# First full version of the fused transformer layer (causal attention plus low-rank FFN, sandwich norms) in raw Bass, pipelined across batches with hand-written semaphores

A Trainium2 kernel in raw Bass, reviewed for correctness before it was run.

## The reference

~~~python
import numpy as np
import jax
import jax.numpy as jnp
def _softmax(x, axis=-1):
    return jax.nn.softmax(x, axis=axis)
def _gelu(x):
    return jax.nn.gelu(x, approximate=True)
def _silu(x):
    return jax.nn.silu(x)
def _sigmoid(x):
    return jax.nn.sigmoid(x)
def _layernorm(x, axis=-1, eps=1e-05):
    m = jnp.mean(x, axis=axis, keepdims=True)
    v = jnp.var(x, axis=axis, keepdims=True)
    return (x - m) / jnp.sqrt(v + eps)
def _scatter_add(tgt, idx, src, axis=0):
    return tgt.at[idx].add(src)
def _segment_sum(src, seg, n):
    return jax.ops.segment_sum(src, seg, n)
kernel_name = 'mk_sandwich_d1_jaxref_r4_0dc602'
def setup_inputs(seed: int=0):
    np.random.seed(seed)
    _w = jnp.asarray
    def _L0_attn_setup():
        import jax, jax.numpy as jnp
        import numpy as np
        D_MODEL = 256
        NUM_HEADS = 16
        D_K = D_MODEL // NUM_HEADS
        B, S = (4, 512)
        key = jax.random.key(seed)
        k1, k2, k3 = jax.random.split(key, 3)
        x = jax.random.normal(k1, (B, S, D_MODEL), dtype=jnp.float32)
        w_qkv = jax.random.normal(k2, (3, NUM_HEADS, D_K, D_MODEL), dtype=jnp.float32) / np.sqrt(D_MODEL)
        w_o = jax.random.normal(k3, (D_MODEL, D_MODEL), dtype=jnp.float32) / np.sqrt(D_MODEL)
        return {'x': x, 'w_qkv': w_qkv, 'w_o': w_o}
    _L0_attn_in = _L0_attn_setup()
    def _L0_ffn_setup():
        import jax, jax.numpy as jnp
        import numpy as np
        D_MODEL, D_FF, RANK = (256, 1024, 64)
        B, S = (4, 1024)
        key = jax.random.key(seed)
        ks = jax.random.split(key, 7)
        return {'x': jax.random.normal(ks[0], (B, S, D_MODEL), dtype=jnp.float32), 'U1': jax.random.normal(ks[1], (D_MODEL, RANK), dtype=jnp.float32) * 0.02, 'V1': jax.random.normal(ks[2], (RANK, D_FF), dtype=jnp.float32) * 0.02, 'b1': jnp.zeros((D_FF,), dtype=jnp.float32), 'U2': jax.random.normal(ks[3], (D_FF, RANK), dtype=jnp.float32) * 0.02, 'V2': jax.random.normal(ks[4], (RANK, D_MODEL), dtype=jnp.float32) * 0.02, 'b2': jnp.zeros((D_MODEL,), dtype=jnp.float32)}
    _L0_ffn_in = _L0_ffn_setup()
    _d = {'L0_attn_x': _L0_attn_in['x'], 'L0_attn_w_qkv': _L0_attn_in['w_qkv'], 'L0_attn_w_o': _L0_attn_in['w_o'], 'L0_ffn_U1': _L0_ffn_in['U1'], 'L0_ffn_V1': _L0_ffn_in['V1'], 'L0_ffn_b1': _L0_ffn_in['b1'], 'L0_ffn_U2': _L0_ffn_in['U2'], 'L0_ffn_V2': _L0_ffn_in['V2'], 'L0_ffn_b2': _L0_ffn_in['b2']}
    _x0 = _d['L0_attn_x']
    _d['L0_attn_x'] = jax.random.normal(jax.random.fold_in(jax.random.key(seed), 1), (8, 1024, 256), dtype=_x0.dtype)
    del _x0
    return _d
def reference(L0_attn_x, L0_attn_w_qkv, L0_attn_w_o, L0_ffn_U1, L0_ffn_V1, L0_ffn_b1, L0_ffn_U2, L0_ffn_V2, L0_ffn_b2):
    def _L0_attn_ref(x, w_qkv, w_o):
        import jax, jax.numpy as jnp
        import numpy as np
        D_MODEL = 256
        NUM_HEADS = 16
        D_K = D_MODEL // NUM_HEADS
        B, S = (4, 512)
        seq_len = x.shape[-2]
        d_k = w_qkv.shape[-2]
        qkv = jnp.einsum('bsm,qhkm->qbhsk', x, w_qkv)
        Q, K, V = (qkv[0], qkv[1], qkv[2])
        scores = jnp.einsum('bhsk,bhtk->bhst', Q, K) / jnp.sqrt(jnp.asarray(d_k, x.dtype))
        causal = jnp.tril(jnp.ones((seq_len, seq_len), dtype=bool))
        scores = jnp.where(causal, scores, -jnp.inf)
        probs = jax.nn.softmax(scores, axis=-1)
        attn = jnp.einsum('bhst,bhtk->bhsk', probs, V)
        b, h, s, k = attn.shape
        attn_cat = jnp.transpose(attn, (0, 2, 1, 3)).reshape(b, s, h * k)
        return jnp.einsum('bsd,md->bsm', attn_cat, w_o)
    def _L0_ffn_ref(x, U1, V1, b1, U2, V2, b2):
        import jax, jax.numpy as jnp
        import numpy as np
        D_MODEL, D_FF, RANK = (256, 1024, 64)
        B, S = (4, 1024)
        P = jnp.einsum('bsd,dr->bsr', x, U1)
        H = jax.nn.gelu(jnp.einsum('bsr,rf->bsf', P, V1) + b1)
        Q = jnp.einsum('bsf,fr->bsr', H, U2)
        return jnp.einsum('bsr,rd->bsd', Q, V2) + b2
    x = L0_attn_x
    x = x + _layernorm(_L0_attn_ref(_layernorm(x, axis=-1), L0_attn_w_qkv, L0_attn_w_o), axis=-1)
    x = x + _layernorm(_L0_ffn_ref(_layernorm(x, axis=-1), L0_ffn_U1, L0_ffn_V1, L0_ffn_b1, L0_ffn_U2, L0_ffn_V2, L0_ffn_b2), axis=-1)
    return x
_drawn_inputs = setup_inputs
def setup_inputs(seed=0):
    import zlib
    import numpy as np
    out = dict(_drawn_inputs(seed))
    spreads = {'L0_ffn_b1': (0.0, 0.1), 'L0_ffn_b2': (0.0, 0.1)}
    factors = {'L0_ffn_U1': 3.59, 'L0_ffn_V1': 3.605}
    for name, (base, spread) in spreads.items():
        noise = np.random.default_rng([zlib.crc32(name.encode()), seed]).standard_normal(out[name].shape)
        drawn = base * np.exp(spread * noise) if base else spread * noise
        out[name] = jnp.asarray(drawn.astype(out[name].dtype))
    for name, factor in factors.items():
        out[name] = (out[name] * factor).astype(out[name].dtype)
    return out
~~~

## The kernel

A first version; none has passed the check yet.

The kernel computes the whole layer one batch element at a time. While the attention of batch b runs, PE gaps take the output projection and FFN of batch b-1, the norm and Q/K projection of batch b+1, and the row maxima of the next head group. Q and K are split into float32r high and low parts and stacked to 48 contraction rows. Two more rows carry the negated row maximum, so the exponential reads scores that are already shifted. Every engine has its own program, ordered by counting semaphores that are cleared at the start of each block.

~~~python
from contextlib import ExitStack
import concourse.bass as bass
from concourse import mybir
F32 = mybir.dt.float32
F32R = mybir.dt.float32r
BF16 = mybir.dt.bfloat16
ALU = mybir.AluOpType
ACT = mybir.ActivationFunctionType
P = 128
DK = 16
QUAD = 4
CH = 512
EPS = 1e-5
NEG = -3.0e38
STACK = 3 * DK
RING = 3
def build(nc, x, w_qkv_t, w_o_t, u1, v1, b1_t, u2, v2, b2, ident_in, out):
    B, S, D = x.shape
    H = D // DK
    RANK = u1.shape[1]
    FF = v1.shape[1]
    NT = S // P
    NC = S // CH
    TC = CH // P
    KD = D // P
    NF = FF // P
    NQ = H // QUAD
    HT = P // DK
    VW = DK + 1
    STEPS = [(c, kt) for c in range(NC) for kt in range(TC * (c + 1))]
    NS = len(STEPS)
    TOTAL = NQ * NS
    def width(k):
        c, kt = STEPS[k]
        first = max(c * CH, kt * P)
        return first, (c + 1) * CH - first
    def diagonal(k):
        c, kt = STEPS[k]
        return kt >= TC * c
    def diagonals(s):
        return sum(diagonal(t % NS) for t in range(s))
    UNITS = [(i, j) for i in range(NT) for j in range(QUAD)]
    SPREAD = 9
    _cols = [width(k)[1] for k in range(SPREAD)]
    _all = sum(i + 1 for i, j in UNITS)
    UNITS_AT, _n, _done = [], 0, 0
    for k in range(SPREAD):
        goal = _all * sum(_cols[:k + 1]) / sum(_cols)
        here = []
        while _n < len(UNITS) and (_done < goal - 0.5 or k == SPREAD - 1):
            here.append(UNITS[_n])
            _done += UNITS[_n][0] + 1
            _n += 1
        UNITS_AT.append(here)
    UNITS_AT += [[] for _ in range(NS - SPREAD)]
    NU = len(UNITS)
    ctx = ExitStack()
    def sb(name, shape, dt=F32):
        return ctx.enter_context(nc.sbuf_tensor(name, shape, dt))
    sems = []
    def sem(name):
        s = ctx.enter_context(nc.semaphore(name))
        sems.append(s)
        return s
    with ctx:
        wqkv = sb("wqkv", [P, KD, 3 * D])
        wo = sb("wo", [P, KD, D])
        u1s = sb("u1s", [P, KD, RANK])
        v1s = sb("v1s", [RANK, FF])
        b1s = sb("b1s", [P, NF])
        u2s = sb("u2s", [P, NF, RANK])
        v2s = sb("v2s", [2 * RANK, D])
        b2s = sb("b2s", [P, D])
        ident = sb("ident", [P, P])
        mask = sb("mask", [P, S], BF16)
        mhalf = sb("mhalf", [P, NT])
        xin = sb("xin", [P, NT, D])
        xnT = sb("xnT", [P, KD, S])
        parts = sb("parts", [P, 2, 2, S], F32R)
        qst = sb("qst", [P, NQ, 2, S], F32R)
        kst = sb("kst", [P, NQ, 2, S], F32R)
        vaug = sb("vaug", [P, NT, H * VW + DK])
        prob = sb("prob", [P, RING, QUAD, CH])
        junk = sb("junk", [P, S], BF16)
        rmax = sb("rmax", [P, QUAD * NT])
        mrow = sb("mrow", [QUAD * NT, 2, P], F32R)
        oacc = sb("oacc", [P, 2, CH])
        rden = sb("rden", [P, TC, QUAD])
        att = sb("att", [P, NT, D])
        xres = sb("xres", [P, NT, D])
        y = sb("y", [P, NT, D])
        x2T = sb("x2T", [P, KD, CH])
        lowT = sb("lowT", [RANK, CH])
        hid = sb("hid", [P, NF, CH])
        attT = hid[:, :, :].rearrange("p f n -> p (f n)")[:, 0:KD * S].rearrange("p (k n) -> p k n", k=KD)
        backT = sb("backT", [2 * RANK, CH])
        bst = sb("bst", [P, 4, TC, 6])
        mv = sb("mv", [P, 4, TC, 2])
        rstd = sb("rstd", [P, 4, TC])
        ps_max = ctx.enter_context(nc.psum_tensor("ps_max", [P, 2, S], F32))
        ps_st = ctx.enter_context(nc.psum_tensor("ps_st", [P, 2, CH], F32))
        ps_pv = ctx.enter_context(nc.psum_tensor("ps_pv", [P, CH], F32))
        ps_side = ctx.enter_context(nc.psum_tensor("ps_side", [P, CH], F32))
        w_loaded = sem("w_loaded")
        consts_set = sem("consts_set")
        xin_loaded = sem("xin_loaded")
        xres_loaded = sem("xres_loaded")
        max_full = sem("max_full")
        max_read = sem("max_read")
        st_full = sem("st_full")
        exp_done = sem("exp_done")
        masked = sem("masked")
        pv_done = sem("pv_done")
        acc_read = sem("acc_read")
        side_full = sem("side_full")
        side_free = sem("side_free")
        high_done = sem("high_done")
        gelu_done = sem("gelu_done")
        stats_done = [sem(f"stats_done{n}") for n in range(4)]
        norm_done = [sem(f"norm_done{n}") for n in range(4)]
        dve_step = sem("dve_step")
        pool_step = sem("pool_step")
        stacked = [sem(f"stacked{g}") for g in range(NQ)]
        mrow_set = sem("mrow_set")
        stored = sem("stored")
        x_b = x.rearrange("b (t p) d -> b p t d", p=P)
        out_b = out.rearrange("b (t p) d -> b p t d", p=P)
        STACK_DMAS = QUAD * 6
        def way_in(tile, later=()):
            return [("qk", tile, which, c) for which in range(2) for c in range(NC)]
        def schedule(prev, nxt):
            at = [[] for _ in range(TOTAL + 2)]
            at[0] += [("v", 0), ("v", 1)]
            at[3] += [("v", 2)]
            at[4] += [("v", 3)]
            for g in range(NQ):
                if g < NQ - 1 or nxt:
                    at[NS * g + SPREAD] += [("m", g)]
                at[NS * g + 6] += [("o", g, 0)]
                at[min(NS * (g + 1) + 1, TOTAL)] += [("o", g, 1)]
            if prev:
                at[1] += [("attT", 0, 0), ("attT", 0, 1)]
                at[2] += [("attT", 1, 0), ("attT", 1, 1)]
                for w in range(4):
                    at[4 + w] += [("wo", w)]
                slot = 12
                for c in range(NC):
                    for job in ffn(c):
                        at[slot] += [job]
                        slot += 1
            if nxt:
                for n, job in enumerate([("xT", c, kt) for c in range(NC) for kt in range(KD)]):
                    at[8 + n] += [job]
                for n, job in enumerate(way_in(0)):
                    at[12 + n] += [job]
                for n, job in enumerate(way_in(1)):
                    at[27 + 2 * n] += [job]
            return at
        def ffn(c):
            return ([("x2T", c, kt) for kt in range(KD)] + [("low", c)]
                    + [("hid", c, f) for f in range(NF)] + [("back", c), ("res", c, 0), ("res", c, 1)])
        def stats_at(prev, nxt):
            t = []
            if nxt:
                t += [(3, 0, 0), (5, 0, 1)]
            if prev:
                t += [(6, 1, 0), (8, 1, 1), (9, 2, 0), (10, 2, 1), (26, 3, 0), (40, 3, 1)]
            return sorted(t)
        def norms_at(prev, nxt):
            t = []
            if nxt:
                t += [(4, 0, 0), (6, 0, 1)]
            if prev:
                t += [(7, 1, 0), (8, 1, 1), (10, 2, 0), (11, 2, 1), (27, 3, 0), (41, 3, 1)]
            return sorted(t)
        def number(at):
            return {job: n for n, job in enumerate(j for jobs in at for j in jobs)}
        def block(b, prev, main, nxt, at, stats, norms, units_at):
            place = number(at)
            last = len(at)
            def m_jobs_before(n):
                return sum(1 for j in list(place)[:n] if j[0] == "m")
            def pe_program(pe):
                unit = 0
                def scores_for_max(g, i, j):
                    nonlocal unit
                    if unit >= 2:
                        pe.wait_ge(max_read, unit - 1)
                    r, p = 64 * (j % 2), j // 2
                    keys = (i + 1) * P
                    for k0 in range(0, keys, CH):
                        k1 = min(k0 + CH, keys)
                        mm = nc.tensor.matmul(ps_max[:, unit % 2, k0:k1], qst[r:r + STACK, g, p, i * P:(i + 1) * P],
                                              kst[r:r + STACK, g, p, k0:k1], start=True, stop=True)
                    mm.then_inc(max_full, 1)
                    unit += 1
                def scores(s, j):
                    g, k = divmod(s, NS)
                    c, kt = STEPS[k]
                    q0, n = width(k)
                    u = QUAD * s + j
                    if u >= 2:
                        pe.wait_ge(exp_done, u - 1)
                    r, p = 64 * (j % 2), j // 2
                    nc.tensor.matmul(ps_st[:, u % 2, 0:n], kst[r:r + STACK + 2, g, p, kt * P:(kt + 1) * P],
                                     qst[r:r + STACK + 2, g, p, q0:q0 + n], start=True, stop=True).then_inc(st_full, 1)
                def times_v(s):
                    g, k = divmod(s, NS)
                    c, kt = STEPS[k]
                    q0, n = width(k)
                    pe.wait_ge(exp_done, QUAD * (s + 1))
                    if diagonal(k):
                        pe.wait_ge(masked, diagonals(s + 1))
                    if kt == 0 and NC * g + c >= 1:
                        pe.wait_ge(acc_read, NC * g + c)
                    if g == 0 and kt % 2 == 0:
                        pe.wait_ge(side_free, place[("v", kt // 2)] + 1)
                    for j in range(QUAD):
                        h = QUAD * g + j
                        mm = nc.tensor.matmul(ps_pv[32 * j:32 * j + 32, q0 - c * CH:q0 - c * CH + n],
                                              vaug[:, kt, h * VW:h * VW + 32], prob[:, s % RING, j, 0:n],
                                              start=(kt == 0), stop=(kt == TC * (c + 1) - 1))
                    mm.then_inc(pv_done, 1)
                def job(what, *a):
                    n = place[(what, *a)]
                    if n:
                        pe.wait_ge(side_free, n)
                    mm = None
                    if what in ("xT", "attT", "x2T"):
                        c, kt = a
                        if what == "attT":
                            src, t0 = att, TC * c
                        else:
                            src, t0 = (xin if what == "xT" else y), TC * c
                            pe.wait_ge(norm_done[0 if what == "xT" else 2], c + 1)
                        for t in range(TC):
                            mm = nc.tensor.transpose(ps_side[:, t * P:(t + 1) * P],
                                                     src[:, t0 + t, kt * P:(kt + 1) * P], ident[:, :])
                    elif what == "qk":
                        tile, which, c = a
                        col = which * D + tile * P
                        for kt in range(KD):
                            mm = nc.tensor.matmul(ps_side[:, :], wqkv[:, kt, col:col + P],
                                                  xnT[:, kt, c * CH:(c + 1) * CH], start=(kt == 0), stop=(kt == KD - 1))
                    elif what in ("v", "wo"):
                        w, = a
                        src, wt, col = (xnT, wqkv, 2 * D) if what == "v" else (attT, wo, 0)
                        for t in range(2):
                            for kt in range(KD):
                                t0 = (2 * w + t) * P
                                mm = nc.tensor.matmul(ps_side[:, t * D:(t + 1) * D], src[:, kt, t0:t0 + P],
                                                      wt[:, kt, col:col + D], start=(kt == 0), stop=(kt == KD - 1))
                    elif what == "m":
                        pe.wait_ge(max_read, NU * (m_jobs_before(n) + 1))
                        mm = nc.tensor.transpose(ps_side[0:QUAD * NT, 0:P], rmax[:, :], ident[:, :])
                    elif what == "o":
                        g, c = a
                        pe.wait_ge(acc_read, NC * g + c + 1)
                        for t in range(TC):
                            mm = nc.tensor.transpose(ps_side[:, t * P:(t + 1) * P],
                                                     oacc[:, c, t * P:(t + 1) * P], ident[:, :])
                    elif what == "low":
                        c, = a
                        for kt in range(KD):
                            mm = nc.tensor.matmul(ps_side[0:RANK, :], u1s[:, kt, :], x2T[:, kt, :],
                                                  start=(kt == 0), stop=(kt == KD - 1))
                    elif what == "hid":
                        c, f = a
                        mm = nc.tensor.matmul(ps_side[:, :], v1s[:, f * P:(f + 1) * P], lowT[:, :], start=True, stop=True)
                    elif what == "back":
                        c, = a
                        pe.wait_ge(gelu_done, c + 1)
                        for f in range(NF):
                            r = RANK * (f % 2)
                            mm = nc.tensor.matmul(ps_side[r:r + RANK, :], u2s[:, f, :], hid[:, f, :],
                                                  start=(f < 2), stop=(f >= NF - 2))
                    elif what == "res":
                        c, w = a
                        for t in range(2):
                            t0 = (2 * w + t) * P
                            mm = nc.tensor.matmul(ps_side[:, t * D:(t + 1) * D], backT[:, t0:t0 + P], v2s[:, :],
                                                  start=True, stop=True)
                    mm.then_inc(side_full, 1)
                for s in range(last):
                    if main and s < TOTAL:
                        g, k = divmod(s, NS)
                        units = units_at[s]
                        g_next = (g + 1) % NQ
                        if k == 0 and units:
                            if g_next in (0, NQ - 1):
                                pe.wait_ge(stacked[g_next], 16 * STACK_DMAS)
                        if k == 0 and g >= 1:
                            pe.wait_ge(mrow_set, 16 * MROW_DMAS * g)
                        done = 0
                        for j in range(QUAD):
                            scores(s, j)
                            upto = len(units) * (j + 1) // QUAD
                            for i, jj in units[done:upto]:
                                scores_for_max(g_next, i, jj)
                            done = upto
                        if s >= 1:
                            times_v(s - 1)
                    elif main and s == TOTAL:
                        times_v(TOTAL - 1)
                    elif not main:
                        if units_at[s]:
                            pe.wait_ge(stacked[0], 16 * STACK_DMAS)
                        for i, jj in units_at[s]:
                            scores_for_max(0, i, jj)
                    for j in at[s]:
                        job(*j)
            def act_program(act):
                highs = 0
                def exponentials(s):
                    g, k = divmod(s, NS)
                    _, n = width(k)
                    if s >= RING:
                        act.wait_ge(pv_done, s - RING + 1)
                    for j in range(QUAD):
                        u = QUAD * s + j
                        act.wait_ge(st_full, u + 1)
                        nc.scalar.activation(prob[:, s % RING, j, 0:n], ps_st[:, u % 2, 0:n], ACT.Exp,
                                             scale=float(DK) ** -0.5).then_inc(exp_done, 1)
                def outputs(s):
                    g, k = divmod(s, NS)
                    c, kt = STEPS[k]
                    if kt != TC * (c + 1) - 1:
                        return
                    act.wait_ge(pv_done, s + 1)
                    if g:
                        act.wait_ge(side_full, place[("o", g - 1, c)] + 1)
                    nc.scalar.activation(oacc[:, c, :], ps_pv[:, :], ACT.Copy).then_inc(acc_read, 1)
                def job(what, *a):
                    nonlocal highs
                    n = place[(what, *a)]
                    if what in ("o", "res"):
                        return
                    act.wait_ge(side_full, n + 1)
                    if what in ("xT", "attT", "x2T"):
                        c, kt = a
                        dst = {"xT": xnT, "attT": attT, "x2T": x2T}[what]
                        c0 = 0 if what == "x2T" else c * CH
                        nc.scalar.activation(dst[:, kt, c0:c0 + CH], ps_side[:, :], ACT.Copy).then_inc(side_free, 1)
                    elif what == "qk":
                        tile, which, c = a
                        if (which, c) == (0, 0) and (tile or main):
                            act.wait_ge(stacked[1 if tile else NQ - 1], 16 * STACK_DMAS)
                        nc.scalar.activation(parts[:, which, 0, c * CH:(c + 1) * CH], ps_side[:, :],
                                             ACT.Copy).then_inc(high_done, 1)
                        highs += 1
                    elif what == "v":
                        w, = a
                        nc.scalar.activation(
                            vaug[:, 2 * w:2 * w + 2, 0:H * VW].rearrange("p t (h e) -> p t h e", e=VW)[:, :, :, 0:DK],
                            ps_side[:, :].rearrange("p (t h e) -> p t h e", t=2, e=DK), ACT.Copy).then_inc(side_free, 1)
                    elif what == "wo":
                        w, = a
                        nc.scalar.activation(y[:, 2 * w:2 * w + 2, :].rearrange("p t d -> p (t d)"), ps_side[:, :],
                                             ACT.Copy).then_inc(side_free, 1)
                    elif what == "m":
                        before = m_jobs_before(n)
                        if before:
                            act.wait_ge(mrow_set, 16 * MROW_DMAS * before)
                        nc.scalar.activation(mrow[:, 0, :], ps_side[0:QUAD * NT, 0:P], ACT.Copy,
                                             scale=-1.0).then_inc(high_done, 1)
                        highs += 1
                    elif what == "low":
                        nc.scalar.activation(lowT[:, :], ps_side[0:RANK, :], ACT.Copy).then_inc(side_free, 1)
                    elif what == "hid":
                        c, f = a
                        nc.scalar.activation(hid[:, f, :], ps_side[:, :], ACT.Identity,
                                             bias=b1s[:, f:f + 1]).then_inc(side_free, 1)
                        if f == NF - 1:
                            act.wait_ge(side_free, n + 1)
                            flat = hid[:, :, :].rearrange("p f n -> p (f n)")
                            nc.scalar.activation(flat, flat, ACT.Gelu_apprx_tanh).then_inc(gelu_done, 1)
                    elif what == "back":
                        nc.scalar.activation(backT[:, :], ps_side[:, :], ACT.Copy).then_inc(side_free, 1)
                for s in range(last):
                    if main and s < TOTAL:
                        exponentials(s)
                        if s >= 1:
                            outputs(s - 1)
                    elif main and s == TOTAL:
                        outputs(TOTAL - 1)
                    for j in at[s]:
                        job(*j)
            def dve_program(dve):
                unit = 0
                steps = 0
                highs = 0
                def step(ins):
                    nonlocal steps
                    steps += 1
                    ins.then_inc(dve_step, 1)
                    return steps
                def maxima(i, j):
                    nonlocal unit
                    dve.wait_ge(max_full, unit + 1)
                    keys = (i + 1) * P
                    nc.vector.tensor_tensor_reduce(
                        out=junk[:, 0:keys], in0=ps_max[:, unit % 2, 0:keys], in1=mask[:, S - keys:S], scale=1.0,
                        scalar=NEG, op0=ALU.add, op1=ALU.max,
                        accum_out=rmax[:, j * NT + i:j * NT + i + 1]).then_inc(max_read, 1)
                    unit += 1
                def statistics(n, c):
                    if n == 0:
                        dve.wait_ge(xin_loaded, 16 * (c + 1))
                        src = xin
                    elif n == 1:
                        dve.wait_ge(side_free, place[("wo", 2 * c + 1)] + 1)
                        src = y
                    elif n == 2:
                        dve.wait_ge(norm_done[1], c + 1)
                        src = xres
                    else:
                        dve.wait_ge(side_free, place[("res", c, 1)] + 1)
                        src = y
                    if c:
                        dve.wait_ge(norm_done[n], c)
                    for t in range(TC):
                        at_ = step(nc.vector.bn_stats(bst[:, n, t, :], src[:, TC * c + t, :]))
                    dve.wait_ge(dve_step, at_)
                    for t in range(TC):
                        ins = nc.vector.bn_aggr(mv[:, n, t, :], bst[:, n, t, :])
                        if t < TC - 1:
                            step(ins)
                    ins.then_inc(stats_done[n], 1)
                def job(what, *a):
                    nonlocal highs
                    n = place[(what, *a)]
                    if what == "qk":
                        tile, which, c = a
                        highs += 1
                        dve.wait_ge(high_done, highs)
                        nc.vector.tensor_tensor(parts[:, which, 1, c * CH:(c + 1) * CH], ps_side[:, :],
                                                parts[:, which, 0, c * CH:(c + 1) * CH].bitcast(F32),
                                                ALU.subtract).then_inc(side_free, 1)
                    elif what == "m":
                        highs += 1
                        dve.wait_ge(high_done, highs)
                        nc.vector.scalar_tensor_tensor(
                            out=mrow[:, 1, :], in0=ps_side[0:QUAD * NT, 0:P], scalar=-1.0,
                            in1=mrow[:, 0, :].bitcast(F32), op0=ALU.mult, op1=ALU.subtract).then_inc(side_free, 1)
                    elif what == "o":
                        g, c = a
                        dve.wait_ge(side_full, n + 1)
                        tiles = ps_side[:, :].rearrange("p (t j e) -> p t j e", t=TC, e=32)
                        at_ = step(nc.vector.reciprocal(rden[:, :, :], tiles[:, :, :, DK]))
                        dve.wait_ge(dve_step, at_)
                        nc.vector.tensor_tensor(
                            att[:, TC * c:TC * (c + 1), g * QUAD * DK:(g + 1) * QUAD * DK]
                            .rearrange("p t (j e) -> p t j e", e=DK),
                            tiles[:, :, :, 0:DK], rden[:, :, :].unsqueeze(3).to_broadcast([P, TC, QUAD, DK]),
                            ALU.mult).then_inc(side_free, 1)
                    elif what == "res":
                        c, w = a
                        dve.wait_ge(side_full, n + 1)
                        t0 = TC * c + 2 * w
                        nc.vector.tensor_tensor(y[:, t0:t0 + 2, :], ps_side[:, :].rearrange("p (t d) -> p t d", t=2),
                                                b2s[:, :].unsqueeze(1).to_broadcast([P, 2, D]),
                                                ALU.add).then_inc(side_free, 1)
                for s in range(last):
                    if s < len(units_at):
                        for i, j in units_at[s]:
                            maxima(i, j)
                    for j in at[s]:
                        job(*j)
                    for when, n, c in stats:
                        if when == s:
                            statistics(n, c)
            def pool_program(pool):
                steps = 0
                def step(ins):
                    nonlocal steps
                    steps += 1
                    ins.then_inc(pool_step, 1)
                    return steps
                def mask_diagonal(s):
                    pool.wait_ge(exp_done, QUAD * (s + 1))
                    tile = prob[:, s % RING, :, 0:P]
                    nc.gpsimd.affine_select(out=tile, in_=tile, compare_op=ALU.is_ge, fill=0.0, base=0,
                                            pattern=[[0, QUAD], [1, P]], channel_multiplier=-1).then_inc(masked, 1)
                def normalise(n, c):
                    pool.wait_ge(stats_done[n], c + 1)
                    var = mv[:, n, :, 1]
                    k = step(nc.gpsimd.tensor_scalar(rstd[:, n, :], var, EPS, None, ALU.add))
                    pool.wait_ge(pool_step, k)
                    k = step(nc.gpsimd.tensor_tensor(out=rstd[:, n, :], in0=rstd[:, n, :], in1=mhalf[:, 0:TC], op=ALU.pow))
                    pool.wait_ge(pool_step, k)
                    if n == 1 and c == 0:
                        pool.wait_ge(xres_loaded, 16)
                    if n == 3:
                        pass
                    for t in range(TC):
                        tt = TC * c + t
                        src = {0: xin, 1: y, 2: xres, 3: y}[n]
                        dst = {0: xin, 1: y, 2: y, 3: y}[n]
                        ins = nc.gpsimd.tensor_scalar(dst[:, tt, :], src[:, tt, :], mv[:, n, t, 0:1],
                                                      rstd[:, n, t:t + 1], ALU.subtract, ALU.mult)
                        if n in (0, 2):
                            if t < TC - 1:
                                step(ins)
                        else:
                            k = step(ins)
                    if n in (1, 3):
                        pool.wait_ge(pool_step, k)
                        dst = xres if n == 1 else y
                        sl = slice(TC * c, TC * (c + 1))
                        ins = nc.gpsimd.tensor_tensor(out=dst[:, sl, :], in0=y[:, sl, :], in1=xres[:, sl, :], op=ALU.add)
                    ins.then_inc(norm_done[n], 1)
                for s in range(last):
                    if main and s < TOTAL and diagonal(s % NS):
                        mask_diagonal(s)
                    for when, n, c in norms:
                        if when == s:
                            normalise(n, c)
            def stack(sp, g):
                for j in range(QUAD):
                    src0 = (QUAD * (g % 2) + j) * DK
                    r, p = 64 * (j % 2), j // 2
                    for dst, which, order in ((qst, 0, (0, 1, 0)), (kst, 1, (0, 0, 1))):
                        for n, part in enumerate(order):
                            sp.dma_start(dst[r + n * DK:r + (n + 1) * DK, g, p, :].bitcast(F32),
                                         parts[src0:src0 + DK, which, part, :].bitcast(F32)).then_inc(stacked[g], 16)
            def max_rows(sp, g, count):
                sp.wait_ge(side_free, place[("m", g)] + 1)
                gn = (g + 1) % NQ
                for j in range(QUAD):
                    r, p = 64 * (j % 2) + STACK, j // 2
                    for part in range(2):
                        sp.dma_start(qst[r + part:r + part + 1, gn, p, :].bitcast(F32).rearrange("a (i q) -> a i q", q=P),
                                     mrow[NT * j:NT * (j + 1), part, :].bitcast(F32)).then_inc(mrow_set, 16)
            def sp_program(sp):
                if prev:
                    sp.dma_start(xres[:, :, :], x_b[bass.ds(b - 1, 1)][0] if not isinstance(b, int) else x_b[b - 1])\
                      .then_inc(xres_loaded, 16)
                if nxt:
                    bn = b + 1
                    for c in range(NC):
                        sl = slice(TC * c, TC * (c + 1))
                        src = x_b[bn] if isinstance(bn, int) else x_b[bass.ds(bn, 1)][0]
                        sp.dma_start(xin[:, sl, :], src[:, sl, :]).then_inc(xin_loaded, 16)
                ms = 0
                if main:
                    stack(sp, NQ - 1)
                    for g in range(NQ):
                        if g < NQ - 1 or nxt:
                            max_rows(sp, g, ms)
                            ms += 1
                        if nxt and g < NQ - 1:
                            sp.wait_ge(side_free, place[("qk", g // 2, 1, NC - 1)] + 1)
                            sp.wait_ge(st_full, QUAD * NS * (g + 1))
                            stack(sp, g)
                elif nxt:
                    for g in range(NQ - 1):
                        sp.wait_ge(side_free, place[("qk", g // 2, 1, NC - 1)] + 1)
                        stack(sp, g)
                    max_rows(sp, NQ - 1, ms)
                    ms += 1
                if prev:
                    for c in range(NC):
                        sp.wait_ge(norm_done[3], c + 1)
                        sl = slice(TC * c, TC * (c + 1))
                        dst = out_b[b - 1] if isinstance(b, int) else out_b[bass.ds(b - 1, 1)][0]
                        sp.dma_start(dst[:, sl, :], y[:, sl, :]).then_inc(stored, 16)
                if main:
                    sp.wait_ge(stacked[NQ - 1], 16 * STACK_DMAS)
                if nxt:
                    for g in range(NQ - 1):
                        sp.wait_ge(stacked[g], 16 * STACK_DMAS)
                if ms:
                    sp.wait_ge(mrow_set, 16 * MROW_DMAS * ms)
                if prev:
                    sp.wait_ge(stored, 16 * NC)
            for s_ in sems:
                nc.sync.sem_clear(s_)
            nc.all_engine_barrier()
            with nc.Block() as blk:
                blk.tensor(pe_program)
                blk.scalar(act_program)
                blk.vector(dve_program)
                blk.gpsimd(pool_program)
                blk.sync(sp_program)
        MROW_DMAS = 2 * QUAD
        with nc.Block() as blk:
            @blk.sync
            def _(sp):
                loads = [(wqkv, w_qkv_t.rearrange("(k p) m -> p k m", p=P)), (wo, w_o_t.rearrange("(k p) m -> p k m", p=P)),
                         (u1s, u1.rearrange("(k p) r -> p k r", p=P)), (v1s, v1), (b1s, b1_t),
                         (u2s, u2.rearrange("(f p) r -> p f r", p=P)),
                         (v2s[0:RANK, :], v2), (v2s[RANK:2 * RANK, :], v2),
                         (b2s, b2.partition_broadcast(P)), (ident, ident_in)]
                for dst, src in loads:
                    sp.dma_start(dst[:], src).then_inc(w_loaded, 16)
                sp.wait_ge(w_loaded, 16 * len(loads))
            @blk.vector
            def _(dve):
                nc.vector.memset(mhalf[:, :], -0.5)
                for r in (32, 96):
                    nc.vector.memset(kst[r:r + 32, :, :, :].bitcast(F32), 1.0)
                    nc.vector.memset(qst[r:r + 32, :, :, :].bitcast(F32), 0.0)
                nc.vector.memset(vaug[:, :, H * VW:], 0.0)
                nc.vector.memset(vaug[:, :, 0:H * VW].rearrange("p t (h e) -> p t h e", e=VW)[:, :, :, DK], 1.0)
            @blk.gpsimd
            def _(pool):
                nc.gpsimd.memset(mask[:, :], 0.0).then_inc(consts_set, 1)
                pool.wait_ge(consts_set, 1)
                tri = mask[:, S - P:S]
                nc.gpsimd.affine_select(out=tri, in_=tri, compare_op=ALU.is_ge, fill=NEG, base=0,
                                        pattern=[[-1, P]], channel_multiplier=1)
        at = [[("xT", c, kt) for c in range(NC) for kt in range(KD)], way_in(0), way_in(1), [], [("m", NQ - 1)]]
        units = [[], [], [], UNITS, []]
        block(-1, False, False, True, at, [(0, 0, 0), (0, 0, 1)], [(0, 0, 0), (0, 0, 1)], units)
        def full(b, prev, nxt):
            units_at = []
            for s in range(TOTAL):
                g, k = divmod(s, NS)
                units_at.append(UNITS_AT[k] if g < NQ - 1 or nxt else [])
            block(b, prev, True, nxt, schedule(prev, nxt), stats_at(prev, nxt), norms_at(prev, nxt), units_at)
        full(0, False, True)
        with nc.Fori(1, B - 1) as b:
            full(b, True, True)
        full(B - 1, True, False)
        at = [[("attT", c, kt) for c in range(NC) for kt in range(KD)] + [("wo", w) for w in range(4)]]
        at += [ffn(0), [], ffn(1), []]
        block(B, True, False, False, at,
              [(0, 1, 0), (0, 1, 1), (0, 2, 0), (0, 2, 1), (2, 3, 0), (4, 3, 1)],
              [(0, 1, 0), (0, 1, 1), (0, 2, 0), (0, 2, 1), (2, 3, 0), (4, 3, 1)], [[] for _ in at])
def kernel(L0_attn_x, L0_attn_w_qkv, L0_attn_w_o, L0_ffn_U1, L0_ffn_V1, L0_ffn_b1, L0_ffn_U2, L0_ffn_V2, L0_ffn_b2):
    import numpy as np
    from concourse import bacc
    from concourse.bass_utils import run_bass_kernel_spmd
    x = np.ascontiguousarray(L0_attn_x)
    d = x.shape[-1]
    arrays = {
        "x": x,
        "w_qkv_t": np.ascontiguousarray(np.asarray(L0_attn_w_qkv).reshape(3 * d, d).T),
        "w_o_t": np.ascontiguousarray(np.asarray(L0_attn_w_o).T),
        "u1": np.ascontiguousarray(L0_ffn_U1),
        "v1": np.ascontiguousarray(L0_ffn_V1),
        "b1_t": np.ascontiguousarray(np.asarray(L0_ffn_b1).reshape(-1, P).T),
        "u2": np.ascontiguousarray(L0_ffn_U2),
        "v2": np.ascontiguousarray(L0_ffn_V2),
        "b2": np.ascontiguousarray(L0_ffn_b2),
        "ident_in": np.eye(P, dtype=np.float32),
    }
    nc = bacc.Bacc("TRN2", target_bir_lowering=False, num_devices=1)
    args = [nc.dram_tensor(n + "_dram", list(a.shape), mybir.dt.from_np(a.dtype), kind="ExternalInput").ap()
            for n, a in arrays.items()]
    out = nc.dram_tensor("out_dram", list(x.shape), F32, kind="ExternalOutput").ap()
    build(nc, *args, out)
    return run_bass_kernel_spmd(nc, [{n + "_dram": a for n, a in arrays.items()}], core_ids=[0]).results[0]["out_dram"]
~~~

## The check

The check is the build for the chip, then a run in the instruction-level simulator with its race detector on. The run must end, and the outputs must be finite and agree with the reference within bounds. The ways it can end:

A. it passes
B. a data race: two accesses to the same memory (SBUF, PSUM or DRAM) that nothing orders, a PSUM bank conflict among them
C. a semaphore race: a wait that different increments can meet, or an increment or clear that is not ordered with a wait and can change what the wait sees
D. deadlock or hang: instructions wait on each other for ever, whether the build finds the cycle, the simulator stops, or the run times out
E. NaN or inf turns up in an output or on the way
F. wrong values: finite, but they differ from the reference by more than the check allows
G. a read of memory that was never written or still holds another tile's data, or an access out of bounds
H. the build refuses the kernel: no space, an operand or instruction that the hardware rules do not allow, or a check of the builder such as low-precision accumulation
I. the chip stops the program with an error

## The review, before the run

**Space.** The SBUF tensors add up to about 208,700 bytes per partition. The Trainium skill's SBUF page gives about 208 KiB (212,992 bytes) usable, so they fit, helped by `attT` aliasing `hid`. PSUM is 4 + 2 + 1 + 1 = 8 banks, exactly full.

**ps_side.** Each job waits `side_free >= n`, and each job kind gives exactly one `side_free`. In `qk` and `m`, ACT reads first, then DVE after `high_done`. Safe.

**ps_max, ps_st, ps_pv.** The first two alternate banks under `max_read >= unit-1` and `exp_done >= u-1`. `ps_pv` is guarded by `acc_read`. `start=(kt == 0)` covers all 512 columns and each head has its own quadrant, so the written-bits are right.

**prob ring.** ACT waits `pv_done >= s-2`. PE waits `exp_done`, and also `masked` on diagonal steps. Safe.

**Deadlock.** With NS=12 and TOTAL=48:
- ACT runs `exponentials(s)` before `outputs(s-1)`, and PE needs only exponentials two units back.
- DVE at slot 10 waits for Pool's `(10,2,0)`, which needs `mask_diagonal(10)`. That needs only scores already issued.
- SP's order `m0, stack 0, m1, stack 1, ...` meets PE's waits at s=12, 24 and 36.
- The epilogue's norm chain also unwinds. No cycle found.

**mrow, rmax.** ACT waits `mrow_set` for all earlier groups before rewriting `mrow`. Two groups of DMAs therefore never share that count in flight. Safe.

**Initialisation.** kst rows 48–49 and 112–113 are 1.0 and are never overwritten. The matching qst rows come from `max_rows`. The vaug tail is zeroed and its ones columns survive. No unwritten read found.

**Numerics.** The hi/lo split keeps three of four products. The bf16 -3e38 mask stays finite. Unmasked future scores go through exp by modest amounts before being zeroed. Weight layouts, the b1 layout, the doubled v2 and tanh GELU match the reference.

**Builder risk.** float32r operands are filled by DMA and memset through `.bitcast(F32)`. `max_rows` pairs a [1,8,128] destination with an [8,128] source. Either could be refused.

**Block boundaries.** `sem_clear` follows the previous block with no explicit barrier before it, so it relies on the Block exit joining and draining the engines. SP waits for its stack, max-row and store DMAs. DVE and Pool wait for the input loads.

**Least trusted: DMA completion order on SP.** In every block with `nxt`, SP issues both halves of xin back to back, each with `.then_inc(xin_loaded, 16)`. Nothing separates them. DVE then does `dve.wait_ge(xin_loaded, 16 * (c + 1))`.

For c=0 the wait is for 16 while up to 32 is in flight. A DMA's 16 is a sum over engines that finish independently. Seven increments from the second DMA plus nine from the first also make 16, and then `bn_stats` reads part of the first half before it lands. The Trainium skill's DMA page describes this case: two in-flight DMAs on one semaphore can meet a wait meant for the first. It happens in the very first pipeline block. It is clean only if the race detector treats one queue's completions as strictly ordered.

A second place leans on the same assumption. Before tile 1 overwrites `parts`, ACT waits `stacked[1 if tile else NQ - 1]`, which is `stacked[1]` only. `stack(sp, 0)` also reads tile 0 from `parts`, and nothing waits for `stacked[0]` before that write. PE's wait on it comes at s=36, after slot 27. In the prologue both stacks are queued back to back. If DMAs are unordered this is a write-after-read race, but it comes later than the xin wait.

**Other same-engine hazards.** `junk` is overwritten by consecutive DVE reductions with engine order only; my assumption, unchecked, is that in-order execution covers this. Reads after writes on DVE and Pool all carry waits.

Chances: A 0.19, B 0.21, C 0.31, D 0.04, E 0.01, F 0.04, G 0.02, H 0.17, I 0.01.

Forecast: C.

## The result

The version failed with a semaphore race.

~~~text
SemaphoreRace: DVE (I-299) waits for semaphore $102 xin_loaded >= 16, which can be met by SP (I-423) (incremented it to 16) and also by SP (I-424) (incremented it to 32): on hardware the wait may pass after either.
~~~

## The repair

A later version passed the same check. Against the failing version:

~~~diff
--- before.py
+++ after.py
@@ -81,7 +81,6 @@
         kst = sb("kst", [P, NQ, 2, S], F32R)
         vaug = sb("vaug", [P, NT, H * VW + DK])
         prob = sb("prob", [P, RING, QUAD, CH])
-        junk = sb("junk", [P, S], BF16)
         rmax = sb("rmax", [P, QUAD * NT])
         mrow = sb("mrow", [QUAD * NT, 2, P], F32R)
         oacc = sb("oacc", [P, 2, CH])
@@ -103,7 +102,7 @@
         ps_side = ctx.enter_context(nc.psum_tensor("ps_side", [P, CH], F32))
         w_loaded = sem("w_loaded")
         consts_set = sem("consts_set")
-        xin_loaded = sem("xin_loaded")
+        xin_loaded = [sem(f"xin_loaded{c}") for c in range(NC)]
         xres_loaded = sem("xres_loaded")
         max_full = sem("max_full")
         max_read = sem("max_read")
@@ -399,13 +398,13 @@
                     dve.wait_ge(max_full, unit + 1)
                     keys = (i + 1) * P
                     nc.vector.tensor_tensor_reduce(
-                        out=junk[:, 0:keys], in0=ps_max[:, unit % 2, 0:keys], in1=mask[:, S - keys:S], scale=1.0,
+                        out=ps_max[:, unit % 2, 0:keys], in0=ps_max[:, unit % 2, 0:keys], in1=mask[:, S - keys:S], scale=1.0,
                         scalar=NEG, op0=ALU.add, op1=ALU.max,
                         accum_out=rmax[:, j * NT + i:j * NT + i + 1]).then_inc(max_read, 1)
                     unit += 1
                 def statistics(n, c):
                     if n == 0:
-                        dve.wait_ge(xin_loaded, 16 * (c + 1))
+                        dve.wait_ge(xin_loaded[c], 16)
                         src = xin
                     elif n == 1:
                         dve.wait_ge(side_free, place[("wo", 2 * c + 1)] + 1)
@@ -540,7 +539,7 @@
                     for c in range(NC):
                         sl = slice(TC * c, TC * (c + 1))
                         src = x_b[bn] if isinstance(bn, int) else x_b[bass.ds(bn, 1)][0]
-                        sp.dma_start(xin[:, sl, :], src[:, sl, :]).then_inc(xin_loaded, 16)
+                        sp.dma_start(xin[:, sl, :], src[:, sl, :]).then_inc(xin_loaded[c], 16)
                 ms = 0
                 if main:
                     stack(sp, NQ - 1)
~~~

## Which parts matter

Each of these was run through the same check:

- only the part of the repair at lines 402 to 402 (from `out=junk[:, 0:keys], in0=ps_max[:, unit % 2, 0:keys], in1=mask[:, S - `) of the failing version: failed with a semaphore race, as before
- the repair without its part at lines 84 to 84 (from `junk = sb("junk", [P, S], BF16)`) of the failing version: passed the check

## Why

**The fault.** In every block with `nxt`, SP starts one DMA per half of `xin`. Both were counted on the same semaphore: `sp.dma_start(xin[:, sl, :], src[:, sl, :]).then_inc(xin_loaded, 16)`. With S = 1024 and CH = 512, NC is 2, so the loop issues two such DMAs and nothing on SP waits between them. DVE then waits per half with `dve.wait_ge(xin_loaded, 16 * (c + 1))`.

For c = 1 the wait is for 32, which is the whole total, and only one state meets it. For c = 0 the wait is for 16 while up to 32 is on its way. A count of 16 does not name a transfer. A DMA's 16 is a sum of increments from engines that finish independently, so some engines may have finished both halves while others have not finished the first.

This is the tool's message. DVE waits for `xin_loaded >= 16`, which SP's I-423 can meet ("incremented it to 16") and so can I-424 ("incremented it to 32"). The semaphore is cleared before each block, so the count starts at 0 each time. The blocks that load `xin` repeat the shape, and the message does not say which block it comes from.

**What would follow.** After the wait, `bn_stats` reads tiles 0 to 3 of `xin`. `normalise(0, 0)` then rewrites those tiles in place, since `dst` for n = 0 is `xin`. A wait that passes early allows statistics over old bytes, and a late part of the first DMA could land on rows already normalised. This is read from the code; the run stopped at the semaphore check.

**What removes it.** Three parts act together:
- `xin_loaded = [sem(f"xin_loaded{c}") for c in range(NC)]`
- `.then_inc(xin_loaded[c], 16)`
- `dve.wait_ge(xin_loaded[c], 16)`

Each semaphore now has one DMA per block, so 16 is its full count and can only mean that this half has landed. Both are created through `sem()`, so they are in `sems` and are cleared at each block start. This cures the ordering and does not merely quiet the checker. Both loads still run at once.

**What has nothing to do with it.** Changing the output of `tensor_tensor_reduce` from `junk` to `ps_max` does not touch `xin_loaded`. Run alone, it failed with a semaphore race as before. Deleting the `junk` allocation is not needed: the repair without that part passed, so its 2 KiB per partition was not a problem either.

**Not settled.** No run keeps `junk` as the reduction's output together with the split semaphores. Back-to-back DVE reductions write the same `junk` bytes with no completion wait of their own between them. Whether the checker would have objected to that next is open. The smallest repair that the reported message supports is the three semaphore parts alone (not run).

## On a chip

Yes, it could do harm: the Trainium skill's DMA page says that two DMAs in flight on one semaphore can let a wait for the first pass early, and reports stale partitions seen on trn2 from exactly that, gone once each in-flight buffer had its own semaphore. Here the statistics could read old `xin` rows and give wrong values with no error; that consequence is read from the code and was not run on a chip.

## The review in hindsight

The review named the cause and the letter. The deciding step was to compare the wait with what was in flight: "For c=0 the wait is for 16 while up to 32 is in flight", followed by a mix of nine and seven increments that also makes 16.

Its second doubtful place is weaker than stated. It says the `parts` overwrite "leans on the same assumption", but that hazard concerns an earlier DMA's reads, not its writes. The Trainium skill's DMA page says that within one queue of one engine a completed later descriptor guarantees that earlier ones have finished reading. `stack(sp, 0)` and `stack(sp, 1)` are issued from SP with the same shapes. The passing version keeps the `stacked[1 if tile else NQ - 1]` wait unchanged, so the check accepts it.

The line that `junk` is safe because "in-order execution covers" it was asserted without support. The repair drops that use of `junk`, and no run shows whether the old form would have passed.

The builder worries about float32r bitcasts and the `max_rows` shapes are closed by the later pass, which keeps those lines.

## What to carry to other kernels

For each wait on a DMA semaphore, add up everything that may have been issued on it by the time the wait passes, including DMAs issued while the wait is still blocked. If that total can exceed the threshold and nothing makes the later DMAs wait for the earlier ones, the count does not say which transfer landed, even when the DMAs come from one queue in order. Give each in-flight buffer its own semaphore, or wait only for the full total. When several DMAs are issued in a loop and consumed piece by piece, check the first piece's wait first: the last one is the full total and hides the problem.
